# Per-step lines for the window starts that the vector engine loads into registers, and a smaller iota

A Trainium2 kernel in raw Bass, reviewed for correctness before it was run.

## The reference

~~~python
import numpy as np
import jax
import jax.numpy as jnp
def _softmax(x, axis=-1):
    return jax.nn.softmax(x, axis=axis)
def _gelu(x):
    return jax.nn.gelu(x, approximate=True)
def _silu(x):
    return jax.nn.silu(x)
def _sigmoid(x):
    return jax.nn.sigmoid(x)
def _layernorm(x, axis=-1, eps=1e-05):
    m = jnp.mean(x, axis=axis, keepdims=True)
    v = jnp.var(x, axis=axis, keepdims=True)
    return (x - m) / jnp.sqrt(v + eps)
def _scatter_add(tgt, idx, src, axis=0):
    return tgt.at[idx].add(src)
def _segment_sum(src, seg, n):
    return jax.ops.segment_sum(src, seg, n)
kernel_name = 'mk_gnn_preln_d1_gnn_r8_da53ee'
def setup_inputs(seed: int=0):
    np.random.seed(seed)
    _w = jnp.asarray
    def _rec_inputs():
        import jax
        import jax.numpy as jnp
        _gk = jax.random.key(seed)
        x = -0.000202 + 1 * jax.random.normal(jax.random.fold_in(_gk, 1), (6250, 128), jnp.float32)
        src = jax.random.randint(jax.random.fold_in(_gk, 2), (200000,), 0, 6250, jnp.int32)
        dst = jnp.minimum((6250 * jax.random.uniform(jax.random.fold_in(_gk, 3), (200000,)) ** 2.0).astype(jnp.int32), 49999)
        _o = jnp.argsort(dst, stable=True)
        src = src[_o]
        dst = dst[_o]
        return (x, src, dst)
    x, src, dst = _rec_inputs()
    def _L0_gnn_setup():
        import jax, jax.numpy as jnp
        import numpy as np
        N_NODES = 6250
        N_EDGES = 50000
        IN_DIM = 128
        HIDDEN = 128
        OUT_DIM = 128
        MIX = 4
        def _gelu(x):
            return jax.nn.gelu(x, approximate=False)
        key = jax.random.key(seed)
        ks = jax.random.split(key, 8)
        X = jax.random.normal(ks[0], (N_NODES, IN_DIM), dtype=jnp.float32)
        edge_index = jax.random.randint(ks[1], (2, N_EDGES), 0, N_NODES, dtype=jnp.int64)
        s = lambda fan_in: 1.0 / np.sqrt(fan_in)
        W1 = jax.random.uniform(ks[2], (HIDDEN, IN_DIM), jnp.float32, -s(IN_DIM), s(IN_DIM))
        b1 = jax.random.uniform(ks[3], (HIDDEN,), jnp.float32, -s(IN_DIM), s(IN_DIM))
        WA = jax.random.uniform(ks[4], (HIDDEN, HIDDEN), jnp.float32, -s(HIDDEN), s(HIDDEN))
        WB = jax.random.uniform(ks[5], (MIX, HIDDEN), jnp.float32, -s(HIDDEN), s(HIDDEN))
        W2 = jax.random.uniform(ks[6], (OUT_DIM, 2 * HIDDEN), jnp.float32, -s(2 * HIDDEN), s(2 * HIDDEN))
        b2 = jax.random.uniform(ks[7], (OUT_DIM,), jnp.float32, -s(2 * HIDDEN), s(2 * HIDDEN))
        return {'X': X, 'edge_index': edge_index, 'W1': W1, 'b1': b1, 'WA': WA, 'WB': WB, 'W2': W2, 'b2': b2}
    _L0_gnn_all = _L0_gnn_setup()
    _L0_gnn_in = {k: v for k, v in _L0_gnn_all.items() if k in ('W1', 'b1', 'WA', 'WB', 'W2', 'b2')}
    del _L0_gnn_all
    return {'x': x, 'src': src, 'dst': dst, 'L0_gnn_W1': _L0_gnn_in['W1'], 'L0_gnn_b1': _L0_gnn_in['b1'], 'L0_gnn_WA': _L0_gnn_in['WA'], 'L0_gnn_WB': _L0_gnn_in['WB'], 'L0_gnn_W2': _L0_gnn_in['W2'], 'L0_gnn_b2': _L0_gnn_in['b2']}
def reference(x, src, dst, L0_gnn_W1, L0_gnn_b1, L0_gnn_WA, L0_gnn_WB, L0_gnn_W2, L0_gnn_b2):
    import jax
    import jax.numpy as jnp
    def _L0_gnn_ref(X, edge_index, W1, b1, WA, WB, W2, b2):
        import jax, jax.numpy as jnp
        import numpy as np
        N_NODES = 6250
        N_EDGES = 50000
        IN_DIM = 128
        HIDDEN = 128
        OUT_DIM = 128
        MIX = 4
        def _gelu(x):
            return jax.nn.gelu(x, approximate=False)
        num_nodes = X.shape[0]
        H = _gelu(X @ W1.T + b1)
        src, dst = (edge_index[0], edge_index[1])
        X_src = H[src]
        W_tar = _gelu(X_src @ WA.T) @ WB.T
        cross = X_src[:, :, None] * W_tar[:, None, :]
        agg = jax.ops.segment_sum(cross, dst, num_segments=num_nodes)
        agg = _gelu(agg)
        out_edge = jnp.einsum('ehm,em->eh', agg[dst], W_tar)
        ones = jnp.ones((src.shape[0],), X.dtype)
        cnt = jax.ops.segment_sum(ones, dst, num_segments=num_nodes)
        agg_node = jax.ops.segment_sum(out_edge, dst, num_segments=num_nodes)
        agg_node = agg_node / jnp.maximum(cnt, 1.0)[:, None]
        feat = _gelu(jnp.concatenate([agg_node, H], axis=1))
        out = feat @ W2.T + b2
        return out
    edge_index = jnp.stack([src, dst])
    h = jnp.maximum(_layernorm(x, axis=-1), 0.0)
    x = x + _L0_gnn_ref(h, edge_index, L0_gnn_W1, L0_gnn_b1, L0_gnn_WA, L0_gnn_WB, L0_gnn_W2, L0_gnn_b2)
    return x
_drawn_inputs = setup_inputs
def setup_inputs(seed=0):
    import zlib
    import numpy as np
    out = dict(_drawn_inputs(seed))
    spreads = {}
    factors = {'L0_gnn_b1': 6.811, 'L0_gnn_WA': 8.0, 'L0_gnn_WB': 8.0}
    for name, (base, spread) in spreads.items():
        noise = np.random.default_rng([zlib.crc32(name.encode()), seed]).standard_normal(out[name].shape)
        drawn = base * np.exp(spread * noise) if base else spread * noise
        out[name] = jnp.asarray(drawn.astype(out[name].dtype))
    for name, factor in factors.items():
        out[name] = (out[name] * factor).astype(out[name].dtype)
    return out
~~~

## The kernel before

This version passed the check below.

Parts that the change does not touch are left out, as marked.

~~~python
import concourse.bass as bass
from concourse import mybir
from contextlib import ExitStack
from functools import partial
P = 128
N = 6250
E = 200000
D = 128
MIX = 4
NT = -(-N // P)
NCH = -(-NT // 4)
EARLY = 10
AHEAD = 6
G = 2
GPS = 7
U = GPS * G
STEPS = -(-E // (P * U))
ET = STEPS * U
NG = ET // G
GP = 112
GC = NG // GP
W = 24
PASSES = -(-N // W)
NACC = N + W
MS = 3
ROW = D + MIX
RS = ROW + 1
PAD_DST = 1 << 20
CG = 4
CT = NT * CG * G
CN = 416
CW = 8
AW = CN + CW
PL = MIX + 1
SPL = 3
WROWS = MIX * SPL
EXACT = 256
AB = 7
NAB = NT // AB
S1 = NT
S2 = PL * NAB
assert CT + (S1 + S2) * U == ET and NAB * AB == NT and AB <= GPS
EPS = 1e-5
RSQRT_BITS = 0x5F3759DF
assert NG == GP * GC and NACC >= NT * P
def gnn_kernel(nc, x, src_e, dst_e, dst_g, w1t, b1, wat, wbt, w2t, b2, out):
    f32 = mybir.dt.float32
    i32 = mybir.dt.int32
    i16 = mybir.dt.int16
    bf16 = mybir.dt.bfloat16
    f16 = mybir.dt.float16
    ALU = mybir.AluOpType
    ACT = mybir.ActivationFunctionType
    AX = mybir.AxisListType
    ctx = ExitStack()
    with ctx:
        def sb(name, shape, dt=f32):
            return ctx.enter_context(nc.sbuf_tensor(name, shape, dt))
        def sem(name):
            return ctx.enter_context(nc.semaphore(name))
        table = nc.dram_tensor("node_table", [NT * P, ROW], f32, kind="Internal").ap()
        parts = nc.dram_tensor("product_parts", [PL, NT, P, SPL * P], bf16, kind="Internal").ap()
        own = nc.dram_tensor("own_part", [P, NT, D], f32, kind="Internal").ap()
        most_d = nc.dram_tensor("largest_counts", [P], f32, kind="Internal").ap()
        sums_d = nc.dram_tensor("mix_sums", [MIX + 1, NT * P], f32, kind="Internal").ap()
        weights_d = nc.dram_tensor("mix_weights", [WROWS, NT * P], bf16, kind="Internal").ap()
        bounds = nc.dram_tensor("window_bounds", [2, NG], i32, kind="Internal").ap()
        counts = sb("counts", [P, NT, AW], bf16)
        x_sb = counts[:, :, :].rearrange("p a n -> p (a n)").bitcast(f32)[:, 0:NT * D]\
            .rearrange("p (a d) -> p a d", d=D)
        words = counts[:, :, :].rearrange("p a n -> p (a n)").bitcast(f32)
        def behind_x(at, size):
            return words[:, NT * D + at:NT * D + at + size]
        ident = behind_x(0, P)
        w1_sb = behind_x(P, D)
# ... lines 76 to 80 left out
        weights = behind_x(0, NT * P // 2).bitcast(bf16)[0:WROWS, :]
        sums_n = behind_x(NT * P // 2, PL * NT).rearrange("p (m a) -> p m a", m=PL)
        acc = sb("acc", [P, PL, NACC])
        accs = acc[0:PL, MIX, :]
        edges = sb("edges", [P, 2, ET], i32)
        src_i, dst_i = edges[:, 0, :], edges[:, 1, :]
        dloc = dst_i.bitcast(f32)
        gmin = sb("gmin", [GP, GC], i32)
        gmax = sb("gmax", [GP, GC], i32)
        gspan = sb("gspan", [GP, GC], i32)
        key_a = sb("key_a", [P, CT])
        key_b = sb("key_b", [P, CT])
        zero = sb("zero", [P, P], bf16)
        iota_a = sb("iota_a", [P, NT * CW], f16)
        iota_b = sb("iota_b", [P, P], bf16)
        hot_a = sb("hot_a", [P, 2, G, NT * CW], bf16)
        choose = hot_a[0:WROWS, :, :, :].rearrange("p b t n -> p (b t n)")[:, 0:MIX * P]\
            .rearrange("p (m n) -> p m n", m=MIX)
        hot_b = sb("hot_b", [P, 2, G, P], bf16)
        most = sb("most", [P, NAB])
        most_p = sb("most_p", [P, 1])
        marks = sb("marks", [1, 4])
        flag = sb("flag", [1, 1], i32)
        span = sb("span", [1, 1], i32)
        idx = sb("idx", [P, U], i32)
        ring = sb("ring", [P, U, RS])
        mask = sb("mask", [P, MS, G, MIX + 1, W])
        iota = sb("iota", [P, MIX + 1, W])
        wb_sb = sb("wb_sb", [P, MIX])
        w2a_sb = sb("w2a_sb", [P, D])
        b1_sb = sb("b1_sb", [P, 1])
        done = sb("done", [P, 1])
        row = sb("row", [P, 2, 4, ROW])
        work = acc[:, MIX - 1, 0:12 * 4 * P].rearrange("p (k n) -> p k n", k=12)
        z = [work[:, i, :].rearrange("p (a d) -> p a d", d=D) for i in (0, 1)]
        hn = [work[:, i, :] for i in (2, 3)]
        ht = [work[:, i, :] for i in (4, 5, 6)]
        gu = [work[:, i, :] for i in (7, 8)]
        gh = [work[:, i, :] for i in (9, 10)]
        stats = work[:, 11, 0:6 * NT].rearrange("p (a s) -> p a s", s=6)
        newton = work[:, 11, 6 * NT:7 * NT]
        room = sb("room", [P, MIX * 4 * P])
        dstg = room[0:GP, 0:GC * G * P].bitcast(i32).rearrange("p (c e) -> p c e", c=GC)
        base_b = room[:, 0:NG].bitcast(i32)
        spans = room[0:1, NG:2 * NG].bitcast(i32)
        tops = room[0:1, 2 * NG:2 * NG + S1 * CG]
        cf = room[:, 0:PL * P].rearrange("p (m d) -> p m d", m=PL)
        rest = room[:, PL * P:2 * PL * P].rearrange("p (m d) -> p m d", m=PL)
        crow = room[:, 2 * PL * P:2 * PL * P + ROW]
        most_r = room[0:1, 2 * PL * P + ROW:2 * PL * P + ROW + P]
        c3 = row[:, :, :, :].rearrange("p b a d -> p (b a d)").bitcast(bf16)[:, 0:PL * SPL * P]\
            .rearrange("p (m s d) -> p m s d", m=PL, s=SPL)
        after_most = 2 * PL * P + ROW + P
        base = room[0:1, after_most:after_most + NG // 2].bitcast(i16)
        base_c = room[0:1, after_most + NG // 2:after_most + (NG + S1 * CG) // 2].bitcast(i16)
        cbuf = room[:, :].bitcast(bf16)[:, 0:AB * SPL * P].rearrange("p (a s d) -> p a s d", a=AB, s=SPL)
        res = room[:, 0:8 * D].rearrange("p (b a d) -> p b a d", b=2, a=4)
        weights_n = room[:, 8 * D:8 * D + MIX * NT].rearrange("p (m a) -> p m a", m=MIX)
        left_n = room[:, 10 * D:10 * D + MIX * NT].rearrange("p (m a) -> p m a", m=MIX)
        parts_n = room[:, 12 * D:12 * D + WROWS * NT // 2].bitcast(bf16)\
            .rearrange("p (m s a) -> p m s a", m=MIX, s=SPL)
        unit = room[:, 15 * D:16 * D]
        fa = [row[:, i, :, :].rearrange("p a d -> p (a d)") for i in (0, 1)]
        ps = ctx.enter_context(nc.psum_tensor("ps", [P, 8, 512], f32))
        XQ = [0, 4, 12, 20, 28, 36, 44, NT]
        XP = len(XQ) - 1
        ld_x = [sem(f"ld_x{i}") for i in range(XP)]
        ld_w = sem("ld_w")
        ld_b2 = sem("ld_b2")
        ld_src = sem("ld_src")
# ... lines 151 to 178 left out
        own_loaded = [sem(f"own_loaded{i}") for i in range(4)]
        marks_ready = sem("marks_ready")
        plane_set = sem("plane_set")
        hots_ready = sem("hots_ready")
# ... lines 183 to 221 left out
        def tiles(c):
            return range(4 * c, min(4 * c + 4, NT))
        def cols(c):
            return slice(512 * c, 512 * c + P * len(tiles(c)))
        def x_part(c):
            return next(q for q in range(XP) if 4 * c < XQ[q + 1])
        def gather_step(pool, n):
            for j in range(GPS):
                pool.wait_ge(idx_ready, GPS * n + j + 1)
                pool.nop(nofuse=True)
                for s in range(G * j, G * j + G):
                    pool.indirect_dma_start(
                        out=ring[:, s, 0:ROW], out_offset=None, in_=table,
                        in_offset=bass.IndirectOffsetOnAxis(ap=idx[:, s:s + 1], axis=0),
                    ).then_inc(gathered[s], 16)
        def index_copy(act, tile, n, j):
            act.wait_ge(group_summed, GPS * n + j + 1)
            nc.scalar.activation(idx[:, G * j:G * j + G], src_i[:, bass.ds(tile + G * j, G)],
                                 ACT.Copy).then_inc(idx_ready, 1)
        def h_rows(act, c):
            k = len(tiles(c))
            act.wait_ge(rows_ready, c + 1)
            if c >= 2:
                act.wait_ge(row_stored[c % 2], 16 * (c // 2))
            nc.scalar.activation(row[:, c % 2, 0:k, 0:D],
                                 ps[:, 4 + c % 2, 0:P * k].rearrange("p (a d) -> p a d", d=D),
                                 ACT.Copy).then_inc(h_copied, 1)
        def node_gelu(act, c):
            k = P * len(tiles(c))
            act.wait_ge(node_ready, c + 1)
            if c >= 2:
                act.wait_ge(out_ready, c - 1)
            nc.scalar.activation(fa[c % 2][:, 0:k], acc[:, 0, cols(c)], ACT.Gelu).then_inc(fa_ready, 1)
        def results(act, c):
            k = len(tiles(c))
            act.wait_ge(out_ready, c + 1)
            if c >= 2:
                act.wait_ge(res_stored[c % 2], 16 * (c // 2))
            nc.scalar.activation(res[:, c % 2, 0:k, :], ps[:, 6 + c % 2, 0:P * k].rearrange("p (a d) -> p a d", d=D),
                                 ACT.Copy).then_inc(res_ready, 1)
        def table_rows(v, c):
            k = len(tiles(c))
            v.wait_ge(rows_ready, c + 1)
            if c >= 2:
                v.wait_ge(row_stored[c % 2], 16 * (c // 2))
            nc.vector.tensor_copy(row[:, c % 2, 0:k, D:ROW],
                                  ps[:, 6, 0:MIX * k].rearrange("p (a m) -> p a m", m=MIX))\
                .then_inc(t_copied, 1)
            v.wait_ge(own_ready, c + 1)
            v.wait_ge(b2_added, c + 1)
            nc.vector.tensor_tensor(x_sb[:, 4 * c:4 * c + k, :], x_sb[:, 4 * c:4 * c + k, :],
                                    ps[:, 7, 0:P * k].rearrange("p (a d) -> p a d", d=D),
                                    ALU.add).then_inc(own_added, 1)
        def window_starts(v, regs, row, first, largest):
            v.load(regs, row[:, bass.ds(first, len(regs))])
            return [v.snap(reg, min_val=0, max_val=largest) for reg in regs]
        start_regs = [nc.vector.alloc_register(f"start_{j}") for j in range(GPS)]
        start_regs_c = [nc.vector.alloc_register(f"start_in_a_{g}") for g in range(CG)]
        def scatter_step(v, tile, group, n, between):
            def masks(j):
                for t in range(G):
                    s = G * j + t
                    v.wait_ge(gathered[s], 16 * n + 16)
                    last = nc.vector.scalar_tensor_tensor(
                        mask[:, j % MS, t, :, :], iota[:, :, :], dloc[:, bass.ds(tile + s, 1)],
                        ring[:, s, D:D + MIX + 1][:, :, None].to_broadcast([P, MIX + 1, W]),
                        ALU.is_equal, ALU.mult)
                last.then_inc(masks_ready, 1)
            starts = window_starts(v, start_regs, base, group, N)
            def add(j):
                v.wait_ge(group_summed, GPS * n + GPS + j + 1)
                v.wait_ge(added, GPS * n + j + 1)
                at = acc[:, :, bass.ds(starts[j], W)]
                nc.vector.tensor_tensor(at, at, ps[:, j % MS, 0:PL * W].rearrange("p (m w) -> p m w", w=W),
                                        ALU.add).then_inc(added, 1)
            for j in range(GPS):
                masks(j)
                if j >= MS - 1:
                    add(j - MS + 1)
                if j in between:
                    between[j]()
            for j in range(GPS - MS + 1, GPS):
                add(j)
        def hots(v, i, g):
            for t in range(G):
                at = bass.ds(G * (CG * i + g) + t, 1)
                nc.vector.tensor_scalar(hot_b[:, g % 2, t, :], iota_b[:, :], key_b[:, at], None, ALU.is_equal)
                last = nc.vector.tensor_scalar(hot_a[:, g % 2, t, :], iota_a[:, :], key_a[:, at], None, ALU.is_equal)
            last.then_inc(hots_ready, 1)
        def add_counts(v, i, g, starts):
            v.wait_ge(counted, CG * i + g + 1)
            v.wait_ge(counts_added, CG * i + g + 1)
            at = counts[:, :, bass.ds(starts[g], CW)]
            nc.vector.tensor_tensor(at, at, ps[:, 3 + g % 2, 0:NT * CW].rearrange("p (a w) -> p a w", w=CW),
                                    ALU.add).then_inc(counts_added, 1)
        def project(pe, c):
            pe.wait_ge(own_loaded[c // 4], 16)
            if c >= 2:
                pe.wait_ge(res_ready, c - 1)
            k = len(tiles(c))
            nc.tensor.matmul(ps[:, 6 + c % 2, 0:P * k], unit, x_sb[:, 4 * c:4 * c + k, :].rearrange("p a d -> p (a d)"),
                             start=True, stop=False)
# ... lines 324 to 328 left out
        def spread_weights(pe, c, h):
# ... lines 330 to 332 left out
            for b in range(2):
                last = nc.tensor.matmul(ps[:, 2 * (t % 3) + b, 0:P * len(tiles(c))], choose[:, 2 * h + b, :],
                                        weights[:, P * 4 * c:P * 4 * c + P * len(tiles(c))], start=True, stop=True)
            last.then_inc(spread, 1)
        def node_rows(pe, c):
            if c >= 2:
                pe.wait_ge(h_copied, c - 1)
            pe.wait_ge(gu_ready, c + 1)
            for j in range(len(tiles(c))):
                nc.tensor.transpose(ps[:, 4 + c % 2, P * j:P * j + P], ht[c % 3][:, P * j:P * j + P], ident)
            if c > 0:
                pe.wait_ge(t_copied, c)
            for j in range(len(tiles(c))):
                m = MIX * j
                last = nc.tensor.matmul(ps[:, 6, m:m + MIX], gu[c % 2][:, P * j:P * j + P],
# ... lines 348 to 355 left out
            last.then_inc(own_ready, 1)
        def sum_step(pe, n, between):
            for j in range(GPS):
                pe.wait_ge(masks_ready, GPS * n + j + 1)
                o = ps[:, j % MS, :]
                for t in range(G):
# ... lines 362 to 369 left out
        def count(pe, i, g):
            pe.wait_ge(hots_ready, CG * i + g + 1)
            for t in range(G):
                last = nc.tensor.matmul(ps[:, 3 + g % 2, 0:NT * CW], hot_b[:, g % 2, t, :], hot_a[:, g % 2, t, :],
# ... lines 374 to 399 left out
        def _(sp_):
# ... lines 401 to 406 left out
            sp_.dma_start(b1_sb[:, :], b1).then_inc(ld_w, 16)
            sp_.dma_start(b2_sb, b2.to_broadcast([P, D])).then_inc(ld_b2, 16)
            sp_.dma_start(dstg, dst_g).then_inc(ld_dstg, 16)
            for q in range(2, XP):
# ... lines 411 to 416 left out
            sp_.wait_ge(st_bounds, 32)
            sp_.dma_start(base_b, bounds[0:1, :].to_broadcast([P, NG])).then_inc(ld_base, 16)
            sp_.dma_start(spans, bounds[1:2, :]).then_inc(ld_base, 16)
            for c in range(NCH):
                k = len(tiles(c))
                sp_.wait_ge(h_copied, c + 1)
                sp_.wait_ge(t_copied, c + 1)
                sp_.dma_start(table[cols(c), :].rearrange("(a p) d -> p a d", p=P),
                              row[:, c % 2, 0:k, :]).then_inc(row_stored[c % 2], 16)
                sp_.wait_ge(own_added, c + 1)
                sp_.dma_start(own[:, 4 * c:4 * c + k, :], x_sb[:, 4 * c:4 * c + k, :])\
                    .then_inc(own_stored[c >= EARLY], 16)
            sp_.sem_inc(parts_free, 1)
            table_stored(sp_)
            sp_.wait_ge(marks_ready, 1)
            sp_.dma_start(crow, table[0:P, :]).then_inc(crow_loaded, 16)
            with sp_.Fori(1, NT) as i:
                sp_.wait_ge(products_made, i)
                sp_.dma_start(crow, table[bass.ds(P * i, P), :]).then_inc(crow_loaded, 16)
                sp_.wait_ge(part_lo, i)
                sp_.dma_start(parts[:, bass.ds(i - 1, 1), :, :].rearrange("m a p x -> p (m a) x"),
                              c3.rearrange("p m s d -> p m (s d)")).then_inc(parts_stored, 16)
                sp_.wait_ge(parts_stored, 16 * i)
# ... lines 440 to 448 left out
            sp_.dma_start(most_r, most_d.rearrange("(a p) -> a p", a=1)).then_inc(most_loaded, 16)
            load_parts(sp_, 1, PL)
            sp_.wait_ge(edges_done, 1)
            sp_.wait_ge(multiplied, S2 + 1)
            sp_.dma_start(sums_d, accs[:, 0:NT * P]).then_inc(sums_stored, 16)
            sp_.wait_ge(sums_stored, 16)
            sp_.dma_start(sums_n, sums_d.rearrange("r (p a) -> p r a", a=NT)).then_inc(sums_loaded, 16)
            sp_.wait_ge(weights_ready, 1)
            sp_.dma_start(weights_d.rearrange("r (p a) -> p r a", a=NT),
                          parts_n.rearrange("p m s a -> p (m s) a")).then_inc(weights_stored, 16)
            sp_.wait_ge(weights_stored, 16)
            sp_.dma_start(weights, weights_d).then_inc(weights_loaded, 16)
            for q in range(4):
                a = slice(16 * q, min(16 * q + 16, NT))
                sp_.dma_start(x_sb[:, a, :], own[:, a, :]).then_inc(own_loaded[q], 16)
            for c in range(NCH):
                store(sp_, c)
            sp_.wait_ge(res_stored[0], 16 * ((NCH + 1) // 2))
            sp_.wait_ge(res_stored[1], 16 * (NCH // 2))
        @block.gpsimd
        def _(pool):
            pool.memset(ident, 0.0).then_inc(consts, 1)
            pool.iota(iota[:, :, :], [[0, MIX + 1], [1, W]], base=0, channel_multiplier=0,
                      allow_small_or_imprecise_dtypes=True).then_inc(consts, 1)
            pool.iota(iota_a[:, :], [[1, NT * CW]], base=0, channel_multiplier=0,
                      allow_small_or_imprecise_dtypes=True).then_inc(consts, 1)
            pool.iota(iota_b[:, :], [[1, P]], base=0, channel_multiplier=0,
                      allow_small_or_imprecise_dtypes=True).then_inc(consts, 1)
            pool.wait_ge(consts, 4)
            pool.affine_select(out=ident, in_=ident, compare_op=ALU.not_equal, fill=1.0,
                               base=0, pattern=[[-1, P]], channel_multiplier=1).then_inc(consts, 1)
            pool.memset(ring[:, :, ROW:RS], 1.0).then_inc(consts, 1)
            pool.memset(zero[:, :], 0.0).then_inc(consts, 1)
            clear = [acc[:, m, NACC * q // 3:NACC * (q + 1) // 3] for m in (*range(MIX - 1), MIX) for q in range(3)]
            assert len(clear) == NCH - 1
            for c in range(NCH):
                if c == 0:
                    pool.wait_ge(ld_b2, 16)
                else:
                    pool.memset(clear[c - 1], 0.0).then_inc(zeroed, 1)
                k = len(tiles(c))
                pool.wait_ge(z_ready, c + 1)
                pool.tensor_tensor(x_sb[:, 4 * c:4 * c + k, :], x_sb[:, 4 * c:4 * c + k, :],
                                   b2_sb[:, None, :].to_broadcast([P, k, D]), ALU.add).then_inc(b2_added, 1)
            pool.wait_ge(own_stored[0], 16 * EARLY)
            pool.memset(words[:, 0:4 * EARLY * D], 0.0).then_inc(zeroed, 1)
            pool.sem_inc(group_summed, GPS)
            for first in (added, counts_added, rest_made, multiplied, product_added):
                pool.sem_inc(first, 1)
            table_stored(pool)
            with pool.Fori(0, S1 + S2) as i:
                gather_step(pool, i)
            general_path(pool, lambda eng, i, n: gather_step(eng, n))
# ... lines 502 to 505 left out
            pool.affine_select(out=unit, in_=unit, compare_op=ALU.not_equal, fill=1.0,
                               base=0, pattern=[[-1, P]], channel_multiplier=1).then_inc(chosen, 1)
            pool.affine_select(out=choose[:, :, :], in_=choose[:, :, :], compare_op=ALU.is_ge, fill=0.0,
                               base=0, pattern=[[-SPL, MIX], [0, P]], channel_multiplier=1).then_inc(chosen, 1)
            pool.wait_ge(chosen, 4)
            pool.affine_select(out=choose[:, :, :], in_=choose[:, :, :], compare_op=ALU.is_ge, fill=0.0,
                               base=SPL - 1, pattern=[[SPL, MIX], [0, P]], channel_multiplier=-1).then_inc(chosen, 1)
            for c in range(NCH):
                pool.wait_ge(prod_ready, 2 * c + 2)
# ... lines 515 to 517 left out
        def _(act):
# ... lines 519 to 528 left out
            for c in range(NCH + 3):
                if c + 1 < NCH:
                    normalise(c + 1)
                if c < NCH:
                    k = P * len(tiles(c))
                    act.wait_ge(zt_ready, c + 1)
                    if c >= 2:
# ... lines 536 to 555 left out
            act.wait_ge(ld_src, 16)
            act.wait_ge(marks_ready, 1)
            nc.scalar.activation(cf[:, MIX, :], iota_b[:, :], ACT.Copy, scale=0.0).then_inc(plane_set, 1)
            act.wait_ge(plane_set, 1)
            nc.scalar.activation(cf[:, MIX, MIX:PL], ring[:, 0, ROW:RS], ACT.Copy).then_inc(plane_set, 1)
            act.wait_ge(plane_set, 2)
            def split_step(i):
# ... lines 563 to 582 left out
            with act.Fori(1, S2) as i:
                for j in range(GPS):
                    index_copy(act, CT + U * S1 + U * i, S1 + i, j)
            def index_step(eng, i, n):
                for j in range(GPS):
                    index_copy(eng, U * i, n, j)
            general_path(act, index_step)
# ... lines 590 to 598 left out
        def _(v):
            link_count = [0]
            def link(ins):
                ins.then_inc(dve, 1)
                link_count[0] += 1
            def chained():
                v.wait_ge(dve, link_count[0])
            def statistics(a0, a1, part):
                v.wait_ge(ld_x[part], 16)
                for a in range(a0, a1):
                    link(nc.vector.bn_stats(stats[:, a, :], x_sb[:, a, :]))
                chained()
                for a in range(a0, a1):
                    link(nc.vector.bn_aggr(mv[:, a, :], stats[:, a, :]))
                chained()
                var, r = mv[:, a0:a1, 1], rstd[:, a0:a1]
                link(nc.vector.tensor_scalar_add(var, var, EPS))
                chained()
                link(nc.vector.tensor_scalar(r.bitcast(i32), var.bitcast(i32), 1, None, ALU.logical_shift_right))
                chained()
                link(nc.vector.tensor_scalar(r.bitcast(i32), r.bitcast(i32), -1.0, float(RSQRT_BITS),
                                             ALU.mult, ALU.add))
                for _ in range(3):
                    chained()
                    link(nc.vector.tensor_tensor(newton[:, a0:a1], r, r, ALU.mult))
                    chained()
                    link(nc.vector.scalar_tensor_tensor(newton[:, a0:a1], newton[:, a0:a1], -0.5, var,
                                                        ALU.mult, ALU.mult))
                    chained()
                    link(nc.vector.scalar_tensor_tensor(r, newton[:, a0:a1], 1.5, r, ALU.add, ALU.mult))
                chained()
                mean = mv[:, a0:a1, 0]
                nc.vector.scalar_tensor_tensor(mean, mean, -1.0, r, ALU.mult, ALU.mult).then_inc(stats_ready, 1)
            for q in (0, 1):
                statistics(XQ[q], XQ[q + 1], q)
            for c in range(NCH + 3):
                if c % 2 == 0 and c // 2 + 2 < XP:
                    q = c // 2 + 2
                    statistics(XQ[q], XQ[q + 1], q)
                if c == 1:
                    v.wait_ge(ld_dstg, 16)
                    nc.vector.tensor_reduce(gmin[:, :], dstg, axis=AX.X, op=ALU.min)
                    link(nc.vector.tensor_reduce(gmax[:, :], dstg, axis=AX.X, op=ALU.max))
                    chained()
                    nc.vector.tensor_tensor(gspan[:, :], gmax[:, :], gmin[:, :], ALU.subtract)\
                        .then_inc(bounds_ready, 1)
                if c >= 3:
                    table_rows(v, c - 3)
            v.wait_ge(ld_base, 32)
            v.wait_ge(ld_dst, 16)
            v.wait_ge(ld_src, 16)
            link(nc.vector.tensor_tensor(dloc.rearrange("p (g t) -> p g t", t=G),
                                         dst_i.rearrange("p (g t) -> p g t", t=G),
                                         base_b[:, :, None].to_broadcast([P, NG, G]), ALU.subtract))
            link(nc.vector.tensor_reduce(span[:, :], spans, axis=AX.X, op=ALU.max))
            link(nc.vector.tensor_reduce(marks[:, 0:1], spans, axis=AX.X, op=ALU.max))
            link(nc.vector.tensor_reduce(marks[:, 1:2], spans[:, 0:S1 * CG], axis=AX.X, op=ALU.max))
            link(nc.vector.tensor_tensor(tops, base_b[0:1, 0:S1 * CG], spans[:, 0:S1 * CG], ALU.add))
            link(nc.vector.tensor_scalar(key_a[:, :].bitcast(i32), src_i[:, 0:CT], P.bit_length() - 1, None,
                                         ALU.logical_shift_right))
            chained()
            link(nc.vector.tensor_reduce(marks[:, 2:3], tops, axis=AX.X, op=ALU.max))
            chained()
            link(nc.vector.tensor_copy(base, base_b[0:1, :]))
            nc.vector.tensor_scalar_min(base_c, base_b[0:1, 0:S1 * CG], float(CN)).then_inc(marks_ready, 1)
            link(nc.vector.scalar_tensor_tensor(key_b[:, :], key_a[:, :].bitcast(i32), -float(P), src_i[:, 0:CT],
                                                ALU.mult, ALU.add))
            link(nc.vector.scalar_tensor_tensor(key_a[:, :], key_a[:, :].bitcast(i32), float(CW), dloc[:, 0:CT],
                                                ALU.mult, ALU.add))
            link(nc.vector.memset(acc[:, MIX - 1, :], 0.0))
            v.wait_ge(own_stored[1], 16 * (NCH - EARLY))
            link(nc.vector.memset(words[:, 4 * EARLY * D:], 0.0))
            v.wait_ge(zeroed, NCH)
            v.wait_ge(marks_ready, 1)
            chained()
            with v.Fori(0, S1) as i:
                starts = window_starts(v, start_regs_c, base_c, CG * i, CN)
                def leave_rest():
                    v.wait_ge(part_hi, i + 1)
                    nc.vector.tensor_tensor(rest, cf, c3[:, :, 0, :], ALU.subtract).then_inc(rest_made, 1)
                def last_part():
                    v.wait_ge(part_mid, i + 1)
                    v.wait_ge(rest_made, i + 2)
                    nc.vector.tensor_tensor(c3[:, :, 2, :], rest, c3[:, :, 1, :], ALU.subtract).then_inc(part_lo, 1)
                scatter_step(v, CT + U * i, S1 * CG + GPS * i, i, {
                    0: lambda: hots(v, i, 0),
                    1: lambda: hots(v, i, 1),
                    2: lambda: (add_counts(v, i, 0, starts), hots(v, i, 2)),
                    4: lambda: (leave_rest(), add_counts(v, i, 1, starts), hots(v, i, 3)),
                    5: lambda: add_counts(v, i, 2, starts),
                    6: lambda: add_counts(v, i, 3, starts),
                })
                last_part()
            def product_steps(m0, m1):
                with v.Fori(m0, m1) as m:
                    with v.Fori(0, NAB) as ab:
                        u = NAB * m + ab
                        n = S1 + u
                        if m1 == 1:
                            nc.vector.tensor_reduce(most[:, bass.ds(ab, 1)], counts[:, bass.ds(AB * ab, AB), 0:CN],
                                                    axis=AX.XY, op=ALU.max).then_inc(most_made, 1)
                        scatter_step(v, CT + U * n, S1 * CG + GPS * n, n, {})
                        v.wait_ge(multiplied, u + 2)
                        v.wait_ge(added, GPS * (n + 1) + 1)
                        at = acc[:, bass.ds(m, 1), 0:CN].rearrange("p m n -> p (m n)")
                        nc.vector.tensor_tensor(at, at, ps[:, 5, 0:CN], ALU.add).then_inc(product_added, 1)
                        v.wait_ge(product_added, u + 2)
                        v.nop(nofuse=True)
            v.wait_ge(counts_added, S1 * CG + 1)
            product_steps(0, 1)
            v.wait_ge(most_made, NAB)
            nc.vector.tensor_reduce(most_p[:, :], most[:, :], axis=AX.X, op=ALU.max).then_inc(most_ready, 1)
            product_steps(1, PL)
            v.wait_ge(most_loaded, 16)
            link(nc.vector.tensor_reduce(marks[:, 3:4], most_r, axis=AX.X, op=ALU.max))
            chained()
            for q, least in enumerate((W, CW, CN, EXACT)):
                link(nc.vector.tensor_scalar(marks[:, q:q + 1], marks[:, q:q + 1], float(least), None, ALU.is_ge))
            chained()
            nc.vector.tensor_reduce(flag[:, :], marks[:, :], axis=AX.X, op=ALU.max).then_inc(flag_ready, 1)
            v.wait_ge(flag_ready, 1)
            flagged = v.value_load(flag[0:1, 0:1], min_val=0, max_val=1)
            with v.If(flagged >= 1):
                nc.vector.memset(acc[:, 0:MIX, :], 0.0).then_inc(cleared, 1)
                nc.vector.memset(accs, 0.0).then_inc(cleared, 1)
                v.wait_ge(cleared, 2)
                widest = v.value_load(span[0:1, 0:1], min_val=0, max_val=N)
                with v.Fori(0, PASSES) as q:
                    with v.If(widest >= q * W):
                        with v.Fori(0, STEPS) as i:
                            scatter_step(v, U * i, GPS * i, S1 + S2 + q * STEPS + i, {})
                        nc.vector.tensor_scalar(base, base, float(W), float(N), ALU.add, ALU.min).then_inc(moved, 1)
                        nc.vector.tensor_scalar_add(iota[:, :, :], iota[:, :, :], float(W)).then_inc(moved, 1)
                        v.wait_ge(moved, 2 * q + 2)
                        v.nop(nofuse=True)
            nc.vector.memset(done[:, :], 0.0).then_inc(edges_done, 1)
            v.wait_ge(sums_loaded, 16)
            count = sums_n[:, MIX, :]
            link(nc.vector.tensor_scalar_max(count, count, 1.0))
            chained()
            link(nc.vector.reciprocal(count, count))
            chained()
            link(nc.vector.tensor_tensor(weights_n, sums_n[:, 0:MIX, :],
                                         count[:, None, :].to_broadcast([P, MIX, NT]), ALU.mult))
            chained()
            link(nc.vector.tensor_copy(parts_n[:, :, 0, :], weights_n))
            chained()
            link(nc.vector.tensor_tensor(left_n, weights_n, parts_n[:, :, 0, :], ALU.subtract))
            chained()
            link(nc.vector.tensor_copy(parts_n[:, :, 1, :], left_n))
            chained()
            nc.vector.tensor_tensor(parts_n[:, :, 2, :], left_n, parts_n[:, :, 1, :], ALU.subtract)\
                .then_inc(weights_ready, 1)
            for c in range(NCH + 1):
                if c < NCH:
                    k = P * len(tiles(c))
                    v.wait_ge(ga_ready, c + 1)
                    for h in range(2):
# ... lines 757 to 766 left out
        def _(pe):
            pe.wait_ge(consts, 7)
            pe.wait_ge(ld_w, 96)
            for c in range(NCH + 3):
                if c < NCH:
                    pe.wait_ge(z_ready, c + 1)
                    if c >= 2:
                        pe.wait_ge(hn_ready, c - 1)
                    for j in range(len(tiles(c))):
                        last = nc.tensor.transpose(ps[:, c % 2, P * j:P * j + P], z[c % 2][:, j, :], ident)
                    last.then_inc(zt_ready, 1)
                if 1 <= c < NCH + 1:
                    b = c - 1
                    k = P * len(tiles(b))
                    pe.wait_ge(hn_ready, b + 1)
                    if b >= 1:
# ... lines 783 to 785 left out
                if 2 <= c < NCH + 2:
                    b = c - 2
                    k = P * len(tiles(b))
                    pe.wait_ge(ht_ready, b + 1)
                    if b >= 1:
# ... lines 791 to 797 left out
            with pe.Fori(0, S1) as i:
                sum_step(pe, i, {1: lambda: count(pe, i, 0), 2: lambda: count(pe, i, 1),
                                 3: lambda: count(pe, i, 2), 5: lambda: count(pe, i, 3)})
            pe.wait_ge(counts_added, S1 * CG + 1)
            with pe.Fori(0, PL) as m:
                with pe.Fori(0, NAB) as ab:
# ... lines 804 to 826 left out
_OUT = "out_dram"
def kernel(x, src, dst, L0_gnn_W1, L0_gnn_b1, L0_gnn_WA, L0_gnn_WB, L0_gnn_W2, L0_gnn_b2):
# ... lines 829 to 851 left out
    for name, a in laid_out.items():
        arrays[f"in_{name}"] = a = _np.ascontiguousarray(a)
        args.append(nc.dram_tensor(f"in_{name}", a.shape, _mybir.dt.from_np(a.dtype), kind="ExternalInput").ap())
    out = nc.dram_tensor(_OUT, (P, NT, D), _mybir.dt.float32, kind="ExternalOutput").ap()
# ... lines 856 to 859 left out
~~~

## The change

Each trip's window starts now sit in one line of eight 16-bit values, so the vector engine loads a whole line into registers instead of seven or four values at an unaligned offset. `base` holds one line per scatter step and `base_c` one per counting step. The unused tail of each line is cleared, so that every loaded byte has been written. `base_c` becomes a buffer of its own, and `iota` is kept once per window and broadcast over the planes, which frees space for it.

~~~diff
--- before.py
+++ after.py
@@ -37,8 +37,11 @@
 EXACT = 256
 AB = 7
 NAB = NT // AB
 S1 = NT
+LINE = 8
+FIRST = NT * CG // GPS
+assert FIRST * GPS == NT * CG
 S2 = PL * NAB
 assert CT + (S1 + S2) * U == ET and NAB * AB == NT and AB <= GPS
 EPS = 1e-5
 RSQRT_BITS = 0x5F3759DF
@@ -104,9 +107,9 @@
         span = sb("span", [1, 1], i32)
         idx = sb("idx", [P, U], i32)
         ring = sb("ring", [P, U, RS])
         mask = sb("mask", [P, MS, G, MIX + 1, W])
-        iota = sb("iota", [P, MIX + 1, W])
+        iota = sb("iota", [P, W])
         wb_sb = sb("wb_sb", [P, MIX])
         w2a_sb = sb("w2a_sb", [P, D])
         b1_sb = sb("b1_sb", [P, 1])
         done = sb("done", [P, 1])
@@ -130,10 +133,10 @@
         most_r = room[0:1, 2 * PL * P + ROW:2 * PL * P + ROW + P]
         c3 = row[:, :, :, :].rearrange("p b a d -> p (b a d)").bitcast(bf16)[:, 0:PL * SPL * P]\
             .rearrange("p (m s d) -> p m s d", m=PL, s=SPL)
         after_most = 2 * PL * P + ROW + P
-        base = room[0:1, after_most:after_most + NG // 2].bitcast(i16)
-        base_c = room[0:1, after_most + NG // 2:after_most + (NG + S1 * CG) // 2].bitcast(i16)
+        base = room[0:1, after_most:after_most + STEPS * LINE // 2].bitcast(i16).rearrange("p (s w) -> p s w", w=LINE)
+        base_c = sb("base_c", [1, S1, LINE], i16)
         cbuf = room[:, :].bitcast(bf16)[:, 0:AB * SPL * P].rearrange("p (a s d) -> p a s d", a=AB, s=SPL)
         res = room[:, 0:8 * D].rearrange("p (b a d) -> p b a d", b=2, a=4)
         weights_n = room[:, 8 * D:8 * D + MIX * NT].rearrange("p (m a) -> p m a", m=MIX)
         left_n = room[:, 10 * D:10 * D + MIX * NT].rearrange("p (m a) -> p m a", m=MIX)
@@ -271,24 +274,24 @@
             v.wait_ge(b2_added, c + 1)
             nc.vector.tensor_tensor(x_sb[:, 4 * c:4 * c + k, :], x_sb[:, 4 * c:4 * c + k, :],
                                     ps[:, 7, 0:P * k].rearrange("p (a d) -> p a d", d=D),
                                     ALU.add).then_inc(own_added, 1)
-        def window_starts(v, regs, row, first, largest):
-            v.load(regs, row[:, bass.ds(first, len(regs))])
-            return [v.snap(reg, min_val=0, max_val=largest) for reg in regs]
-        start_regs = [nc.vector.alloc_register(f"start_{j}") for j in range(GPS)]
-        start_regs_c = [nc.vector.alloc_register(f"start_in_a_{g}") for g in range(CG)]
-        def scatter_step(v, tile, group, n, between):
+        def window_starts(v, regs, lines, line, largest, used):
+            v.load(regs, lines[:, bass.ds(line, 1), :].rearrange("p s w -> p (s w)"))
+            return [v.snap(reg, min_val=0, max_val=largest) for reg in regs[:used]]
+        start_regs = [nc.vector.alloc_register(f"start_{j}") for j in range(LINE)]
+        start_regs_c = [nc.vector.alloc_register(f"start_in_a_{g}") for g in range(LINE)]
+        def scatter_step(v, tile, line, n, between):
             def masks(j):
                 for t in range(G):
                     s = G * j + t
                     v.wait_ge(gathered[s], 16 * n + 16)
                     last = nc.vector.scalar_tensor_tensor(
-                        mask[:, j % MS, t, :, :], iota[:, :, :], dloc[:, bass.ds(tile + s, 1)],
+                        mask[:, j % MS, t, :, :], iota[:, None, :].to_broadcast([P, PL, W]), dloc[:, bass.ds(tile + s, 1)],
                         ring[:, s, D:D + MIX + 1][:, :, None].to_broadcast([P, MIX + 1, W]),
                         ALU.is_equal, ALU.mult)
                 last.then_inc(masks_ready, 1)
-            starts = window_starts(v, start_regs, base, group, N)
+            starts = window_starts(v, start_regs, base, line, N, GPS)
             def add(j):
                 v.wait_ge(group_summed, GPS * n + GPS + j + 1)
                 v.wait_ge(added, GPS * n + j + 1)
                 at = acc[:, :, bass.ds(starts[j], W)]
@@ -467,9 +470,9 @@
             sp_.wait_ge(res_stored[1], 16 * (NCH // 2))
         @block.gpsimd
         def _(pool):
             pool.memset(ident, 0.0).then_inc(consts, 1)
-            pool.iota(iota[:, :, :], [[0, MIX + 1], [1, W]], base=0, channel_multiplier=0,
+            pool.iota(iota[:, :], [[1, W]], base=0, channel_multiplier=0,
                       allow_small_or_imprecise_dtypes=True).then_inc(consts, 1)
             pool.iota(iota_a[:, :], [[1, NT * CW]], base=0, channel_multiplier=0,
                       allow_small_or_imprecise_dtypes=True).then_inc(consts, 1)
             pool.iota(iota_b[:, :], [[1, P]], base=0, channel_multiplier=0,
@@ -643,8 +646,10 @@
                     nc.vector.tensor_tensor(gspan[:, :], gmax[:, :], gmin[:, :], ALU.subtract)\
                         .then_inc(bounds_ready, 1)
                 if c >= 3:
                     table_rows(v, c - 3)
+            link(nc.vector.memset(base[:, :, GPS:LINE], 0))
+            link(nc.vector.memset(base_c[:, :, CG:LINE], 0))
             v.wait_ge(ld_base, 32)
             v.wait_ge(ld_dst, 16)
             v.wait_ge(ld_src, 16)
             link(nc.vector.tensor_tensor(dloc.rearrange("p (g t) -> p g t", t=G),
@@ -658,10 +663,11 @@
                                          ALU.logical_shift_right))
             chained()
             link(nc.vector.tensor_reduce(marks[:, 2:3], tops, axis=AX.X, op=ALU.max))
             chained()
-            link(nc.vector.tensor_copy(base, base_b[0:1, :]))
-            nc.vector.tensor_scalar_min(base_c, base_b[0:1, 0:S1 * CG], float(CN)).then_inc(marks_ready, 1)
+            link(nc.vector.tensor_copy(base[:, :, 0:GPS], base_b[0:1, :].rearrange("p (s w) -> p s w", w=GPS)))
+            nc.vector.tensor_scalar_min(base_c[:, :, 0:CG], base_b[0:1, 0:S1 * CG].rearrange("p (s w) -> p s w", w=CG),
+                                        float(CN)).then_inc(marks_ready, 1)
             link(nc.vector.scalar_tensor_tensor(key_b[:, :], key_a[:, :].bitcast(i32), -float(P), src_i[:, 0:CT],
                                                 ALU.mult, ALU.add))
             link(nc.vector.scalar_tensor_tensor(key_a[:, :], key_a[:, :].bitcast(i32), float(CW), dloc[:, 0:CT],
                                                 ALU.mult, ALU.add))
@@ -671,17 +677,17 @@
             v.wait_ge(zeroed, NCH)
             v.wait_ge(marks_ready, 1)
             chained()
             with v.Fori(0, S1) as i:
-                starts = window_starts(v, start_regs_c, base_c, CG * i, CN)
+                starts = window_starts(v, start_regs_c, base_c, i, CN, CG)
                 def leave_rest():
                     v.wait_ge(part_hi, i + 1)
                     nc.vector.tensor_tensor(rest, cf, c3[:, :, 0, :], ALU.subtract).then_inc(rest_made, 1)
                 def last_part():
                     v.wait_ge(part_mid, i + 1)
                     v.wait_ge(rest_made, i + 2)
                     nc.vector.tensor_tensor(c3[:, :, 2, :], rest, c3[:, :, 1, :], ALU.subtract).then_inc(part_lo, 1)
-                scatter_step(v, CT + U * i, S1 * CG + GPS * i, i, {
+                scatter_step(v, CT + U * i, FIRST + i, i, {
                     0: lambda: hots(v, i, 0),
                     1: lambda: hots(v, i, 1),
                     2: lambda: (add_counts(v, i, 0, starts), hots(v, i, 2)),
                     4: lambda: (leave_rest(), add_counts(v, i, 1, starts), hots(v, i, 3)),
@@ -696,9 +702,9 @@
                         n = S1 + u
                         if m1 == 1:
                             nc.vector.tensor_reduce(most[:, bass.ds(ab, 1)], counts[:, bass.ds(AB * ab, AB), 0:CN],
                                                     axis=AX.XY, op=ALU.max).then_inc(most_made, 1)
-                        scatter_step(v, CT + U * n, S1 * CG + GPS * n, n, {})
+                        scatter_step(v, CT + U * n, FIRST + n, n, {})
                         v.wait_ge(multiplied, u + 2)
                         v.wait_ge(added, GPS * (n + 1) + 1)
                         at = acc[:, bass.ds(m, 1), 0:CN].rearrange("p m n -> p (m n)")
                         nc.vector.tensor_tensor(at, at, ps[:, 5, 0:CN], ALU.add).then_inc(product_added, 1)
@@ -725,11 +731,11 @@
                 widest = v.value_load(span[0:1, 0:1], min_val=0, max_val=N)
                 with v.Fori(0, PASSES) as q:
                     with v.If(widest >= q * W):
                         with v.Fori(0, STEPS) as i:
-                            scatter_step(v, U * i, GPS * i, S1 + S2 + q * STEPS + i, {})
+                            scatter_step(v, U * i, i, S1 + S2 + q * STEPS + i, {})
                         nc.vector.tensor_scalar(base, base, float(W), float(N), ALU.add, ALU.min).then_inc(moved, 1)
-                        nc.vector.tensor_scalar_add(iota[:, :, :], iota[:, :, :], float(W)).then_inc(moved, 1)
+                        nc.vector.tensor_scalar_add(iota[:, :], iota[:, :], float(W)).then_inc(moved, 1)
                         v.wait_ge(moved, 2 * q + 2)
                         v.nop(nofuse=True)
             nc.vector.memset(done[:, :], 0.0).then_inc(edges_done, 1)
             v.wait_ge(sums_loaded, 16)
~~~

## The check

The check is the build for the chip, then a run in the instruction-level simulator with its race detector on. The run must end, and the outputs must be finite and agree with the reference within bounds. The ways it can end:

A. it passes
B. a data race: two accesses to the same memory (SBUF, PSUM or DRAM) that nothing orders, a PSUM bank conflict among them
C. a semaphore race: a wait that different increments can meet, or an increment or clear that is not ordered with a wait and can change what the wait sees
D. deadlock or hang: instructions wait on each other for ever, whether the build finds the cycle, the simulator stops, or the run times out
E. NaN or inf turns up in an output or on the way
F. wrong values: finite, but they differ from the reference by more than the check allows
G. a read of memory that was never written or still holds another tile's data, or an access out of bounds
H. the build refuses the kernel: no space, an operand or instruction that the hardware rules do not allow, or a check of the builder such as low-precision accumulation
I. the chip stops the program with an error

## The review, before the run

**Index arithmetic.** NT=49, GPS=7, CG=4, STEPS=112, NG=784. `FIRST` = 196/7 = 28. The old first group, `S1*CG + GPS*i`, equals 7·(28+i), so line `FIRST + i` holds the same seven starts. The product steps use lines 77 to 111, and the general path uses 0 to 111. `base_c` has 49 lines of four. All of this matches the old groups.

**Registers.** Eight registers are loaded per line, but only `regs[:used]` are snapped. Tail values, whatever they are, never become an address. The five extra registers are a small build risk.

**iota.** `iota[:, None, :].to_broadcast([P, PL, W])` repeats the row that the old pattern `[[0, MIX + 1], [1, W]]` wrote. The general path still adds W once per pass. `consts` still receives the same number of increments.

**Space.** `iota` gives back 384 bytes per partition and `base_c` takes 784. Adding up the visible tensors gives about 212.5 KB, or about 212.8 KB with 32-byte rounding. The limit is about 208 KiB, so it is tight but fits.

**`base_c`.** It is a fresh buffer. Its memset and `tensor_scalar_min` touch disjoint columns. `marks_ready` and `chained()` precede the loop's loads.

**`base` inside `room`.** This place deserves the least trust.
- `after_most` = 1280 + 132 + 128 = 1540.
- `base` covers words 1540 to 1987 of partition 0, inside the 2048 words of `room`.
- `spans` is `room[0:1, NG:2 * NG]`, words 784 to 1567.
- `tops` is words 1568 to 1763.

So `base` shares words 1540 to 1567 with `spans`. The old code was safe. Its first write to `base` was the `tensor_copy`, which came after `v.wait_ge(ld_base, 32)` and after `chained()` had closed every read of `spans` and `tops`.

The new `link(nc.vector.memset(base[:, :, GPS:LINE], 0))` stands before `v.wait_ge(ld_base, 32)`. Element 7 of line s is the upper half of word 1543 + 4s. Lines 0 to 6 therefore write into words 1543, 1547, …, 1567. Those are `spans` entries 759, 763, …, 783.

The same bytes are the destination of `sp_.dma_start(spans, bounds[1:2, :]).then_inc(ld_base, 16)`. That DMA is issued before the sync engine's table loop, and the vector engine waits on `ld_base` only after the memset.

**Whether anything else orders the two.**
- `table_rows` waits on `rows_ready`, `row_stored`, `own_ready` and `b2_added`.
- `row_stored` comes from later DMAs on the same queue. The Trainium skill's DMA page says completion is not in order per issuing engine and that only the full semaphore count means all data has landed.
- `bounds_ready` orders the reads of `dstg` before the bounds store, and so only before the spans load is issued.
- No visible sync-engine wait on `ld_base` follows the issue.

The DMA write and the vector memset are therefore likely two unordered writes to the same bytes. Simulated time probably puts the DMA far earlier, and small spans have a zero upper half anyway. The numbers would likely survive, but a happens-before race detector may still report the pair.

**A second overlap.** `tops` is written over the cleared tails of lines 7 to 55 with no `chained()` after the memset. Both run on the vector engine in order, so this is weaker. It does mean those tails do not stay zero, which is harmless because they are unused.

**Repair.** Put the `base` memset beside the `tensor_copy`, after the `ld_base` wait and after the `chained()` that closes the reads of `spans` and `tops`.

**Semaphores and hangs.** The two new `link` calls raise `dve` and `link_count` together. `masks_ready`, `added`, `counts_added` and `group_summed` are untouched. No deadlock is seen.

**Numerics.** Starts reach at most 6250 and fit 16 bits. The arithmetic is unchanged.

Chances: A 10%, B 80%, C 1%, D 1%, E 0.5%, F 1.5%, G 1%, H 4.5%, I 0.5%.

Forecast: B.

## The result

The version failed with a data race.

~~~text
RaceCondition: Single-core race (core 0)
READ(room) without proper synchronization with prior op WRITE(room) which is DVE instruction #219, but this READ is only synchronized with DVE instructions through #216.
Prior Instruction I-1621 : DVE Memset out=[dt.int16@room_set+3087:[[4096, 1], [8, 112]]] mode=Const constant=0  update:S[dve_chain]++1
Current Instruction I-1627 : DVE TensorReduce out=[dt.int32@span_set:[[1, 1], [1, 1]]] in=[dt.int32@room_set+784:[[2048, 1], [1, 784]]] op=AluOpType.max axis=AxisListType.X  update:S[dve_chain]++1
~~~

## The repair

A later version passed the same check. Against the failing version:

~~~diff
--- before.py
+++ after.py
@@ -641,35 +641,35 @@
                 if c == 1:
                     v.wait_ge(ld_dstg, 16)
                     nc.vector.tensor_reduce(gmin[:, :], dstg, axis=AX.X, op=ALU.min)
                     link(nc.vector.tensor_reduce(gmax[:, :], dstg, axis=AX.X, op=ALU.max))
                     chained()
                     nc.vector.tensor_tensor(gspan[:, :], gmax[:, :], gmin[:, :], ALU.subtract)\
                         .then_inc(bounds_ready, 1)
                 if c >= 3:
                     table_rows(v, c - 3)
-            link(nc.vector.memset(base[:, :, GPS:LINE], 0))
-            link(nc.vector.memset(base_c[:, :, CG:LINE], 0))
             v.wait_ge(ld_base, 32)
             v.wait_ge(ld_dst, 16)
             v.wait_ge(ld_src, 16)
             link(nc.vector.tensor_tensor(dloc.rearrange("p (g t) -> p g t", t=G),
                                          dst_i.rearrange("p (g t) -> p g t", t=G),
                                          base_b[:, :, None].to_broadcast([P, NG, G]), ALU.subtract))
             link(nc.vector.tensor_reduce(span[:, :], spans, axis=AX.X, op=ALU.max))
             link(nc.vector.tensor_reduce(marks[:, 0:1], spans, axis=AX.X, op=ALU.max))
             link(nc.vector.tensor_reduce(marks[:, 1:2], spans[:, 0:S1 * CG], axis=AX.X, op=ALU.max))
             link(nc.vector.tensor_tensor(tops, base_b[0:1, 0:S1 * CG], spans[:, 0:S1 * CG], ALU.add))
             link(nc.vector.tensor_scalar(key_a[:, :].bitcast(i32), src_i[:, 0:CT], P.bit_length() - 1, None,
                                          ALU.logical_shift_right))
             chained()
             link(nc.vector.tensor_reduce(marks[:, 2:3], tops, axis=AX.X, op=ALU.max))
             chained()
+            link(nc.vector.memset(base[:, :, GPS:LINE], 0))
+            link(nc.vector.memset(base_c[:, :, CG:LINE], 0))
             link(nc.vector.tensor_copy(base[:, :, 0:GPS], base_b[0:1, :].rearrange("p (s w) -> p s w", w=GPS)))
             nc.vector.tensor_scalar_min(base_c[:, :, 0:CG], base_b[0:1, 0:S1 * CG].rearrange("p (s w) -> p s w", w=CG),
                                         float(CN)).then_inc(marks_ready, 1)
             link(nc.vector.scalar_tensor_tensor(key_b[:, :], key_a[:, :].bitcast(i32), -float(P), src_i[:, 0:CT],
                                                 ALU.mult, ALU.add))
             link(nc.vector.scalar_tensor_tensor(key_a[:, :], key_a[:, :].bitcast(i32), float(CW), dloc[:, 0:CT],
                                                 ALU.mult, ALU.add))
             link(nc.vector.memset(acc[:, MIX - 1, :], 0.0))
             v.wait_ge(own_stored[1], 16 * (NCH - EARLY))
~~~

## Which parts matter

Each of these was run through the same check:

- only the part of the repair at lines 650 to 651 (from `link(nc.vector.memset(base[:, :, GPS:LINE], 0))`) of the failing version: read memory that it had not written, or went out of bounds ("RuntimeError: Attempt to read data for sbuf tensor base_c (id: 34) accessed memory that's partially uninitialized")
- only the part of the repair at lines 667 to 667 (from `link(nc.vector.tensor_copy(base[:, :, 0:GPS], base_b[0:1, :].rearrange`) of the failing version: failed with a data race, as before

## Why

The message names two vector-engine instructions. The earlier one is `DVE Memset out=[dt.int16@room_set+3087:[[4096, 1], [8, 112]]]`. `after_most` is 2·5·128 + 132 + 128 = 1540 words, so the first 16-bit element of `base` is 3080 and column 7 of line 0 is 3087. With a step of 8 and 112 lines, this is `link(nc.vector.memset(base[:, :, GPS:LINE], 0))`.

The later one reads `room_set+784`, 784 words, into `span_set`. That is `link(nc.vector.tensor_reduce(span[:, :], spans, axis=AX.X, op=ALU.max))`, since `spans` is `room[0:1, NG:2 * NG]`, words 784 to 1567.

Column 7 of line s lies in the upper half of word 1543 + 4s. Lines 0 to 6 fall in words 1543 to 1567, which are also entries 759 to 783 of `spans`. The reduce therefore reads bytes that the memset wrote.

Both are issued by the vector engine, but nothing between them waits for the memset. The code there waits on `ld_base`, `ld_dst` and `ld_src`, which count DMAs. `link` raises `dve`, and in the printed code only `chained()` waits on it. The next `chained()` stands after the `key_a` shift, past the read. Hence the memset is DVE instruction 219 while the read is ordered only through 216.

The version before had no such pair. Its first write to `base` was the `tensor_copy`, behind two `chained()` calls that closed every read of `spans` and `tops`. The clearing of the line tails was placed early, while that part of `room` still belonged to `spans`.

By the same arithmetic, `tops` (words 1568 to 1763) is written over the tails of lines 7 to 55 with no `chained()` in between. The message does not reach that pair.

The repair moves both memsets behind the second `chained()`. There the load has been waited for, and the reductions of `spans` and `tops` are complete. The `base` memset then writes memory whose old contents are dead. The later `chained()` before `with v.Fori(0, S1) as i:` orders it before the register loads. This cures the fault and does not merely silence the check.

The runs of parts agree:
- Adding the late memsets while keeping the early ones still fails with a data race, so the early placement is the fault.
- Deleting the early memsets without adding late ones fails with a read of partly unwritten `base_c`. The loads take whole lines of eight, while `tensor_scalar_min` fills only four columns, so the clearing of `base_c`, at least, is needed.

`base_c` is its own buffer, so its memset plays no part in the reported overlap. Moving only the `base` memset should be enough (not run). A `chained()` after the old memsets would order the reported pair, but it could still clear half-words of live `spans` data and would leave the memset ahead of the `ld_base` wait (not run).

The tool did not report the memset against the DMA that fills `spans`. The tool printed one pair only, and parts of the kernel are left out. The moved memset follows the `ld_base` wait, so it is ordered after that DMA as well.

The new line indices, `FIRST`, and the broadcast `iota` have nothing to do with the fault; they stand unchanged in the version that passed.

## On a chip

Probably little harm here. The Trainium skill's VectorE page reports stale same-engine reads on trn2 when nothing separates the two operations, and says one intervening vector operation removes them; the code has two between the memset and the reduce. The bytes cleared are the upper halves of seven `spans` entries, already zero if those spans are non-negative and below 65,536, so the result would most likely stand; no chip run is shown.

## The review in hindsight

The letter and the guilty line were right. The deciding step was laying out `room` in words and finding that "`base` shares words 1540 to 1567 with `spans`" while the new memset stood ahead of the waits that had protected it. The proposed repair has the place that later passed.

The pair it named was not the reported one. It rested the forecast on the DMA into `spans` against the memset, whereas the tool reported the memset against the vector engine's own reduction of `spans`.

The weak step was "Both run on the vector engine in order, so this is weaker." It was said of `tops`, and it took issue order on one engine as some protection; the read of `spans` by the reduce was never listed as a pair at all. The code shows the opposite convention: `statistics` calls `chained()` between dependent vector instructions, and `tops` is followed by `chained()` before it is reduced. Listing every reader of words 1540 to 1567 up to the next `chained()` would have given the reported pair.

## What to carry to other kernels

When an initialising write is added to a buffer that aliases others, work out its word range and check that a wait orders it after the last use of whatever lived there before, a DMA that is still filling it included. Treat two dependent vector-engine instructions as unordered until a wait that covers the completion of the first, or an explicit drain, stands between them (here waits on DMA semaphores stood between and did not help): the race check reported such a pair here, and the Trainium skill's VectorE page says in-order issue alone does not make such a read safe. If a load is widened to a whole line, the padding must be written too, as the run without the memsets showed.
